# A change to a kernel

A Trainium2 kernel in Tile. Each change is traced through the code before it is run; then its result is given, and at the end why.

## The inputs

The reference program's inputs, by name, type and shape:

~~~text
x: float32 [8, 256, 256]
ctx_768: float32 [8, 120, 192]
L0_attn_in_proj_weight: float32 [768, 256]
L0_attn_in_proj_bias: float32 [768]
L0_attn_out_proj_weight: float32 [256, 256]
L0_attn_out_proj_bias: float32 [256]
L0_xattn_Wq: float32 [256, 256]
L0_xattn_bq: float32 [256]
L0_xattn_Wk: float32 [192, 256]
L0_xattn_bk: float32 [256]
L0_xattn_Wv: float32 [192, 256]
L0_xattn_bv: float32 [256]
L0_ffn_gate_w: float32 [256, 8]
L0_ffn_w1: float32 [8, 256, 1024]
L0_ffn_b1: float32 [8, 1024]
L0_ffn_w2: float32 [8, 1024, 256]
L0_ffn_b2: float32 [8, 256]
L1_attn_qw: float32 [256, 256]
L1_attn_kw: float32 [256, 256]
L1_attn_vw: float32 [256, 256]
L1_attn_ow: float32 [256, 256]
L1_xattn_w_q: float32 [256, 256]
L1_xattn_b_q: float32 [256]
L1_xattn_w_k: float32 [192, 256]
L1_xattn_b_k: float32 [256]
L1_xattn_w_v: float32 [192, 256]
L1_xattn_b_v: float32 [256]
L1_xattn_w_o: float32 [256, 256]
L1_xattn_b_o: float32 [256]
L1_ffn_gate_w: float32 [32, 256]
L1_ffn_w_gate_up: float32 [32, 256, 256]
L1_ffn_w_down: float32 [32, 128, 256]
L1_ffn_shared_w_gate_up: float32 [256, 256]
L1_ffn_shared_w_down: float32 [128, 256]
L2_attn_Wq: float32 [256, 256]
L2_attn_bq: float32 [256]
L2_attn_Wkd: float32 [256, 128]
L2_attn_bkd: float32 [128]
L2_attn_Wku: float32 [64, 512]
L2_attn_bku: float32 [512]
L2_attn_Wo: float32 [256, 256]
L2_attn_bo: float32 [256]
L2_xattn_W_d2v: float32 [256, 192]
L2_xattn_b_d2v: float32 [256]
L2_xattn_W_img: float32 [256, 256]
L2_xattn_b_img: float32 [256]
L2_xattn_W_txt: float32 [256, 256]
L2_xattn_b_txt: float32 [256]
L2_xattn_W_att0: float32 [128, 256]
L2_xattn_b_att0: float32 [128]
L2_xattn_W_att1: float32 [128, 256]
L2_xattn_b_att1: float32 [128]
L2_xattn_W_f1: float32 [1024, 512]
L2_xattn_b_f1: float32 [1024]
L2_xattn_W_f2: float32 [256, 1024]
L2_xattn_b_f2: float32 [256]
L2_ffn_Wq: float32 [512, 256]
L2_ffn_keys: float32 [4, 128, 2, 64]
L2_ffn_down_embed: float32 [4096, 256]
L2_ffn_up_embed: float32 [4096, 256]
L2_ffn_Wg: float32 [1024, 256]
L2_ffn_Wu: float32 [1024, 256]
L2_ffn_Wd: float32 [256, 1024]
L3_attn_in_proj_w: float32 [256, 512]
L3_attn_in_proj_b: float32 [512]
L3_attn_conv_w: float32 [256, 1, 3]
L3_attn_conv_b: float32 [256]
L3_attn_logit_a: float32 [256]
L3_attn_ssm_b: float32 [256]
L3_attn_ssm_c: float32 [256]
L3_attn_ssm_d: float32 [256]
L3_attn_out_proj_w: float32 [256, 256]
L3_attn_out_proj_b: float32 [256]
L3_attn_ln_w: float32 [256]
L3_attn_ln_b: float32 [256]
L3_xattn_Wq: float32 [256, 512]
L3_xattn_Wk: float32 [192, 512]
L3_xattn_Wv: float32 [192, 512]
L3_xattn_Wo: float32 [512, 256]
L3_xattn_bo: float32 [256]
L3_ffn_w1: float32 [256, 1024]
L3_ffn_b1: float32 [1024]
L3_ffn_w2: float32 [1024, 256]
L3_ffn_b2: float32 [256]
~~~

## The kernel

This version passes the check below. Parts that the changes do not touch are left out, as marked.

~~~python
import math
from contextlib import ExitStack
from itertools import chain
import numpy as np
import concourse.bass as bass
import concourse.tile as tile
from concourse import bass_isa, mybir
from concourse.masks import make_identity
F32 = mybir.dt.float32
BF16 = mybir.dt.bfloat16
I32 = mybir.dt.int32
U32 = mybir.dt.uint32
AF = mybir.ActivationFunctionType
ALU = mybir.AluOpType
AX = mybir.AxisListType
PSUM = bass.MemoryType.PSUM
P = 128
B, S, D = 8, 256, 256
NT = B * S // P
NTOK = B * S
# ... lines 21 to 33 left out
class Net:
    def __init__(self, ctx: ExitStack, tc: tile.TileContext, ins, out):
        self.tc, self.nc, self.ins, self.out = tc, tc.nc, ins, out
        nc = self.nc
        self.const = ctx.enter_context(tc.tile_pool(name="const", bufs=1))
# ... lines 39 to 41 left out
        self.ident = self.const.tile([P, P], F32, name="ident")
        make_identity(nc, self.ident)
        self.ones = self.const.tile([1, P], F32, name="ones")
        nc.gpsimd.memset(self.ones, 1.0)
        self.X = self.const.tile([P, NT, D], F32, name="X")
        self.xT = self.const.tile([P, 2, NTOK], F32, name="xT")
        self.xT4 = self.xT.rearrange("p c (t n) -> p c t n", n=P)
        for b in range(B):
            nc.sync.dma_start(
                self.X[:, 2 * b : 2 * b + 2, :],
# ... lines 52 to 55 left out
        self.consts = self.const.tile([P, ins["consts"].shape[1]], F32, name="consts")
        nc.scalar.dma_start(self.consts, ins["consts"])
        self.earlier = self.const.tile([P, P], BF16, name="earlier")
        nc.vector.tensor_copy(self.earlier, self.cst("earlier"))
        self.causal = self.const.tile([P, P], BF16, name="causal")
        nc.vector.tensor_scalar(self.causal, self.cst("later"), -1e30, None, ALU.mult)
        self.later_k = self.const.tile([P, P], BF16, name="later_k")
        nc.vector.tensor_scalar(self.later_k, self.cst("sooner"), -1e30, None, ALU.mult)
        self.other = self.const.tile([P, P], BF16, name="other")
        nc.vector.tensor_scalar(self.other, self.cst("other"), -1e30, None, ALU.mult)
        self.ident_bf = self.const.tile([P, P], BF16, name="ident_bf")
        nc.vector.tensor_copy(self.ident_bf, self.ident)
        self.ones_bf = self.const.tile([P, P], BF16, name="ones_bf")
        nc.gpsimd.memset(self.ones_bf, 1.0)
        self.ctxT = self.const.tile([P, 2, NCTX], F32, name="ctxT")
        nc.scalar.dma_start(self.ctxT, ins["ctxT"].rearrange("p (c n) -> p c n", c=2))
        self.gate1 = self.const.tile([P, 2, 32], F32, name="gate1")
        nc.scalar.dma_start(self.gate1, ins["l1f_gate"].rearrange("p (c n) -> p c n", c=2))
        self.avg = self.const.tile([P, 2, B], F32, name="avg")
        self.w_scale = self.const.tile([P, len(L2X)], F32, name="w_scale")
        self.half = self.const.tile([P, 2], F32, name="half")
        nc.gpsimd.memset(self.half, -0.5)
# ... lines 78 to 83 stand in the diff
    def col(self, name):
        o, n = LAYOUT.cols[name]
        return self.cols[:, o : o + n]
    def cst(self, name):
        o, n = LAYOUT.consts[name]
        return self.consts[:, o : o + n]
    def load(self, *specs, rows=(), flat=None, spare=0):
        self.wset ^= 1
        srcs = [self.ins[name] for name, _ in specs]
        brow = [LAYOUT.rows[name] for name in rows]
        total = sum(src.shape[1] for src in srcs) + sum(n for _, n in brow) + spare
        whole = self.wpool.tile([P, total], F32, name=f"w{self.wset}")
        out, o = [], 0
        for (name, kc), src in zip(specs, srcs):
# ... lines 98 to 101 left out
        for at, n in brow:
            self.nc.sync.dma_start(whole[0:1, o : o + n], self.ins["rows"][:, at : at + n])
            out.append(whole[0:1, o : o + n])
            o += n
        if spare:
            out.append(whole[:, o:])
        return (out, whole) if flat else out
    def mm(self, out, pairs, bias=None, m=P):
        last = len(pairs) - 1
        for n, (lhsT, rhs) in enumerate(pairs):
            self.nc.tensor.matmul(out, lhsT=lhsT, rhs=rhs, start=n == 0, stop=n == last and bias is None)
# ... lines 113 to 142 left out
    def transpose_into_xT(self, i0, step):
        nc = self.nc
        pt = self.ps_t.tile([P, 2, 2, P], F32, name="pt")
        for c in range(2):
            for j in range(2):
                nc.tensor.transpose(pt[:, c, j, :], self.X[:, i0 + j * step, c * P : (c + 1) * P], self.ident)
        nc.scalar.copy(self.xT4[:, :, i0 : i0 + step + 1 : step, :], pt)
    def finish(self, i0, step, z, last=False):
        self.finish_x(i0, step, z, last)
        if not last:
            self.transpose_into_xT(i0, step)
    def finish_x(self, i0, step, z, last=False):
        nc = self.nc
        mv, r = self.norm_stats(z, 2)
        for j in range(2):
            i = i0 + j * step
            nc.vector.tensor_scalar(
                self.X[:, i, :], z[:, j, :], mv[:, j, 0:1], r[:, j : j + 1], ALU.subtract, ALU.mult
            )
            if last:
                nc.sync.dma_start(self.out[i // 2, (i % 2) * P : (i % 2 + 1) * P, :], self.X[:, i, :])
    def start(self):
        nc = self.nc
        xg = self.xT.rearrange("p c (g n) -> p c g n", n=P)
        for b in range(B):
            pt = self.ps_t.tile([P, 2, 2, P], F32, name="pt")
            for c in range(2):
                for j in range(2):
                    nc.tensor.transpose(pt[:, c, j, :], self.X[:, 2 * b + j, c * P : (c + 1) * P], self.ident)
            src = pt.rearrange("p c j (a g) -> p c g (j a)", g=16)
            for c in range(2):
                (nc.vector.tensor_copy if c else nc.scalar.copy)(xg[:, c, :, 16 * b : 16 * b + 16], src[:, c])
    def load_l0_attn(self):
        return self.load(*((f"l0a_w{n}", 2) for n in "qkvo"), rows=("l0a_bv", "l0a_bout"))
    def l0_attn(self, w):
        nc = self.nc
        wq, wk, wv, wo, bv, bo = w
        rows = [slice(32 * r, 32 * r + 32) for r in range(4)]
        of = [slice(0, P), slice(P, 2 * P)]
        xs = self.xT.rearrange("p c (g n) -> p c g n", n=P)
        with ExitStack() as ctx:
            work, low, vps = self.attn16_pools(ctx, "a0", P, 2)
            pool = ctx.enter_context(self.tc.tile_pool(name="a0a", bufs=1))
            aT = pool.tile([P, 2, NTOK], F32, name="aT")
            bv, bo = self.everywhere(bv, work, "bv"), self.everywhere(bo, work, "bo")
            groups = aT.rearrange("p c (n g) -> p c g n", g=16)
            other = self.other.unsqueeze(1).to_broadcast([P, 4, P])
            q, k = {}, {}
            def pair(t):
                src = xs[:, :, 2 * t : 2 * t + 4, :]
                qv, kv = (work.tile([P, 2, 2, 512], F32, name=name) for name in ("qv", "kv"))
                self.project16(qv, wq, src, self.col("l0a_bq"), 512, "q")
                self.project16(kv, wk, src, self.col("l0a_bk"), 512, "k")
                for n in range(4):
                    pv = self.bank([P, 512])[:, :D]
                    self.mm(pv, [(src[:, c, n, :], wv[:, c, :]) for c in range(2)])
                    self.values16(vps[t // 2 % 2][:, n // 2, n % 2, :], pv, P, bv)
                for n in range(2):
                    q[t + n], k[t + n] = (v[:, :, :, n * S : (n + 1) * S] for v in (qv, kv))
            def largest(t, j):
                low5 = low[t % 2][:, j].rearrange("p m (r u w) -> p r m u w", u=2, w=16)
                self.four_banks(
                    [P, 4, P],
                    (lambda sc: sc, other),
                    lambda r: [
                        (2 * m + u, q[t][rows[r], u, m, of[j]], k[t][rows[r], u, m, of[j]])
                        for m in range(2) for u in range(2)
                    ],
                    lambda r, sc: nc.vector.tensor_reduce(low5[:, r, :, :, 0], sc, AX.X, ALU.max, negate=True),
                )
            def exps(t, m):
                e = work.tile([P, 4, 2, 2, P], F32, name="e0")
                self.four_banks(
                    [P, 4, P],
                    (lambda sc: sc, other),
                    lambda r: [
                        (2 * u + j, k[t][rows[r], u, m, of[j]], q[t][rows[r], u, m, of[j]])
# ... lines 220 to 238 left out
            def project_out(b):
# ... lines 240 to 242 left out
                po = self.bank([P, 2, D])
# ... lines 244 to 268 left out
    def project_T(self, dst, w, src, n, ps, bias=None, scale=1.0):
# ... lines 270 to 272 left out
        for m in range(dst.shape[1]):
            for o in range(0, n, 512):
                e = min(o + 512, n)
                pp = ps.tile([P, 512], F32, name="pp")
# ... lines 277 to 287 left out
    def l0_xattn(self, w):
        nc, tc = self.nc, self.tc
        wq, wk, wv, bv = w
        with (
            tc.tile_pool(name="x0", bufs=1) as pool,
            tc.tile_pool(name="x0w", bufs=3) as work,
            tc.tile_pool(name="x0p", bufs=2, space=PSUM) as ps,
# ... lines 295 to 301 left out
                pv = ps.tile([P, 512], F32, name="pp")
# ... lines 303 to 328 left out
                    pa = ps.tile([P, 512], F32, name="pp")
# ... lines 330 to 335 left out
        work = ctx.enter_context(tc.tile_pool(name=name + "w", bufs=2))
# ... lines 337 to 381 left out
    def largest16(self, qv, kv, low, sizes, causal):
        nc = self.nc
        rows = [slice(32 * r, 32 * r + 32) for r in range(4)]
        later = self.causal.unsqueeze(1)
# ... lines 386 to 422 left out
    def exps16(self, qv, kv, sizes, causal, work):
        nc = self.nc
        rows = [slice(32 * r, 32 * r + 32) for r in range(4)]
        later = self.later_k.unsqueeze(1)
# ... lines 427 to 448 left out
    def divided16(self, out, av, work, parts=1):
# ... lines 450 to 460 left out
        both = work.tile([P, 2 * P], F32, name="sides")
# ... lines 462 to 465 left out
    def sums16(self, b, e, vps, sizes, wo, bo, work, then=None):
        nc = self.nc
        last = len(sizes) - 1
# ... lines 469 to 486 left out
        def project_out():
            z = work.tile([P, 2, D], F32, name="z")
            po = self.bank([P, 2, D])
# ... lines 490 to 498 left out
    def attention16(self, project, low, vps, sizes, causal, wo, bo, work, then=None):
# ... lines 500 to 509 left out
        before = []
        for b in range(B):
# ... lines 512 to 514 left out
            here, e = self.exps16(q[b], k[b], sizes, causal, work)
# ... lines 516 to 531 left out
    def project16(self, dst, w, src, bias, n, kind):
# ... lines 533 to 538 left out
        for u in range(2):
            for m in range(2):
                own = self.cst(f"{kind}own{u}")
# ... lines 542 to 545 left out
                        both = self.tmp.tile([P, 1], F32, name="both")
# ... lines 547 to 549 left out
                    both = self.tmp.tile([P, 1], F32, name="both")
# ... lines 551 to 562 left out
    def l1_xattn(self, w):
        nc = self.nc
        wq, wk, wv, wo, bv, bo = w
        with ExitStack() as ctx:
            work, low, vps = self.attn16_pools(ctx, "x1", SC, 1)
            bv, bo = self.everywhere(bv, work, "bv"), self.everywhere(bo, work, "bo")
# ... lines 569 to 582 left out
            def choose(b):
                xd = self.xd1[1 + b * S : 1 + (b + 1) * S, :].rearrange("(t p) d -> p t d", p=P)
# ... lines 585 to 602 left out
                    total = self.w_sums[:, j : j + 1] if not a else work.tile([P, 1], F32, name="more")
# ... lines 604 to 613 left out
    def l2_attn(self, w):
        nc = self.nc
        wq, wkd, wku, wo, bku, bo = w
        with ExitStack() as ctx:
            work, low, vps = self.attn16_pools(ctx, "a2", P, 2)
            bku, bo = self.everywhere(bku, work, "bku"), self.everywhere(bo, work, "bo")
# ... lines 620 to 637 left out
    def l1_attn(self, w):
        nc = self.nc
        wq, wqs, wk, wks, wv, wo = w
        turn = self.consts[:, LAYOUT.consts["cos"][0] : LAYOUT.consts["sin"][0] + S]
        turn = turn.rearrange("p (c s) -> p c s", c=2).unsqueeze(2).to_broadcast([P, 2, 2, S])
        with ExitStack() as ctx:
            work, low, vps = self.attn16_pools(ctx, "a1", P, 2)
            def project(b, vp):
                xs = self.xT[:, :, b * S : (b + 2) * S]
                qv, kv = (work.tile([P, 2, 2, 512], F32, name=name) for name in ("qv", "kv"))
                for m in range(2):
                    for dst, ws, kind in ((kv, (wk, wks), "k"), (qv, (wq, wqs), "q")):
                        t = work.tile([P, 2, 2, S], F32, name="turned")
# ... lines 651 to 656 left out
                        for u in range(2):
                            nc.scalar.activation(
                                dst[:, u, m, :], t[:, 0], AF.Identity,
                                scale=self.cst(f"{kind}own{u}"),
# ... lines 661 to 691 left out
        before = pool.tile([P, NT + 1, E], BF16, name="before")
# ... lines 693 to 710 left out
    def in_dram(self, pool, dram):
        nc = self.nc
        xd = dram.tile([NTOK + 1, D], F32, name="xd")
# ... lines 714 to 721 left out
    def takers(self, place, group, K, pool, work, ps, keep):
# ... lines 723 to 728 left out
        own = pool.tile([P, NT, K, 2, n], BF16, name="own")
# ... lines 730 to 738 left out
                at = work.tile([P, places], BF16, name="at")
# ... lines 740 to 752 left out
    def gather_rows(self, out, table, index, rows=None):
        self.nc.gpsimd.indirect_dma_start(
            out=out,
            out_offset=None,
            in_=table,
            in_offset=bass.IndirectOffsetOnAxis(ap=index, axis=0),
            **({} if rows is None else dict(bounds_check=rows - 1, oob_is_err=False)),
        )
# ... lines 761 to 772 left out
    def l0_ffn(self, w):
        nc, tc = self.nc, self.tc
        (gate,) = w
        E, FC = 8, 8
        NB = NT + E - 1
        with (
            tc.tile_pool(name="f0", bufs=1) as pool,
            tc.tile_pool(name="f0w", bufs=3) as work,
            tc.tile_pool(name="f0d", bufs=1, space=bass.MemoryType.DRAM) as dram,
        ):
            with tc.tile_pool(name="f0r", bufs=1, space=PSUM) as ps:
# ... lines 784 to 804 left out
            xd = self.in_dram(pool, dram)
# ... lines 806 to 820 left out
            with tc.tile_pool(name="f0t", bufs=1, space=PSUM) as ps:
# ... lines 822 to 833 left out
            turns = [n // 2 + n % 2 * first for n in range(NB)]
            same = pool.tile([P, NB], F32, name="same")
# ... lines 836 to 843 left out
            with tc.tile_pool(name="f0p", bufs=2, space=PSUM) as ps:
                for turn, n in enumerate(turns):
# ... lines 846 to 853 left out
                    hT = work.tile([P, FC, P], F32, name="hT")
# ... lines 855 to 863 left out
                    py = ps.tile([P, D], F32, name="py")
# ... lines 865 to 885 left out
    def route1(self, E, K, C, gw, slot, pool, work, ps, keep):
# ... lines 887 to 902 left out
        before = pool.tile([P, NT + 1, E], BF16, name="before")
        nc.vector.memset(before[:, 0, :], 0.0)
        own = pool.tile([P, K, 2, NT, E], BF16, name="own")
# ... lines 906 to 934 left out
                at = work.tile([P, C], BF16, name="at", bufs=4)
# ... lines 936 to 961 left out
        nc.vector.tensor_tensor(gw, best[:, :, :K], best[:, :, 0:1].to_broadcast([P, NT, K]), ALU.subtract)
        nc.scalar.activation(gw, gw, AF.Exp)
        total = pool.tile([P, NT], F32, name="total")
        nc.vector.tensor_reduce(total, gw, AX.X, ALU.add)
        nc.vector.reciprocal(total, total)
        nc.vector.tensor_tensor(gw, gw, total.unsqueeze(2).to_broadcast([P, NT, K]), ALU.mult)
        return take.rearrange("p n b -> p (n b)")
    def l1_ffn(self, w):
        nc, tc = self.nc, self.tc
        E, K, C = 32, 4, 256
        DROP = E * C
        with (
            tc.tile_pool(name="f1", bufs=1) as keep,
            tc.tile_pool(name="f1w", bufs=3) as work,
            tc.tile_pool(name="f1d", bufs=1, space=bass.MemoryType.DRAM) as dram,
            ExitStack() as ctx,
        ):
# ... lines 979 to 983 left out
            slot = keep.tile([P, NT, K], U32, name="slot")
            xd = self.xd1
            nc.gpsimd.partition_all_reduce(self.w_scale, self.w_sums[:, : len(L2X)], P, bass_isa.ReduceOp.add)
            with (
                tc.tile_pool(name="f1q", bufs=1) as pool,
                tc.tile_pool(name="f1r", bufs=1, space=PSUM) as ps,
# ... lines 990 to 992 left out
            yd = dram.tile([DROP + 1, D], F32, name="yd")
# ... lines 994 to 996 left out
            with tc.tile_pool(name="f1p", bufs=2, space=PSUM) as ps:
                shT = pool.tile([P, NTOK], F32, name="shT")
                for o in range(0, NTOK, 256):
# ... lines 1000 to 1006 left out
                for e in range(E):
# ... lines 1008 to 1010 left out
                    wd = we[:, 2 * D :]
                    xeT = [self.gathered_T(xd, take[:, 2 * e + n : 2 * e + n + 1], work) for n in range(2)]
# ... lines 1013 to 1019 left out
                    hT = work.tile([P, 256], F32, name="hT")
                    self.silu_mul(hT, ph[:, 0, :], ph[:, 1, :], [P, 256], work)
                    py = ps.tile([P, 2, D], F32, name="py")
                    for n in range(2):
                        self.mm(py[:, n, :], [(hT[:, n * P : (n + 1) * P], wd)])
# ... lines 1025 to 1027 left out
                with tc.tile_pool(name="x2a", bufs=2, space=PSUM) as ps2:
                    self.prepare_l2_xattn(pool, ps2)
                for i in range(0, NT, 2):
                    z = work.tile([P, 2, D], F32, name="z")
                    for j in range(2):
                        t = i + j
                        po = ps.tile([P, 2, D], F32, name="py")
                        self.mm(po[:, 0, :], [(shT[:, t * P : (t + 1) * P], sd)])
                        acc = work.tile([P, D], F32, name="acc")
                        nc.vector.tensor_tensor(acc, po[:, 0, :], self.X[:, t, :], ALU.add)
                        for k in range(K):
                            y = work.tile([P, D], F32, name="yg", bufs=6)
                            self.gather_rows(y, yd, slot[:, t, k : k + 1])
# ... lines 1041 to 1045 left out
    def product_keys(self, qT, keys, work, ps):
        nc = self.nc
        H, K = 4, 8
        top = work.tile([P, 2, H, K], F32, name="top")
        top_i = work.tile([P, 2, H, K], U32, name="top_i")
        for half in range(2):
            r = slice(64 * half, 64 * half + 64)
            psim = ps.tile([P, 4, P], F32, name="pp")
# ... lines 1054 to 1056 left out
            nc.scalar.copy(sim, psim)
# ... lines 1058 to 1061 left out
            yield
        pairs = work.tile([P, H, K, K], F32, name="pairs", bufs=1)
        nc.vector.tensor_tensor(
            pairs,
            top[:, 0].unsqueeze(3).to_broadcast([P, H, K, K]),
            top[:, 1].unsqueeze(2).to_broadcast([P, H, K, K]),
            ALU.add,
        )
        best = work.tile([P, H, K], F32, name="best")
        best_i = work.tile([P, H, K], U32, name="best_i")
        for h in range(H):
# ... lines 1073 to 1075 left out
        yield
        which = work.tile([P, 2, H * K], I32, name="which")
        flat = best_i.rearrange("p h k -> p (h k)").bitcast(I32)
        nc.vector.tensor_single_scalar(which[:, 0, :], flat, 3, ALU.arith_shift_right)
        nc.vector.tensor_single_scalar(which[:, 1, :], flat, 7, ALU.bitwise_and)
        which_f = work.tile([P, 2 * H, K], F32, name="which_f")
        nc.vector.tensor_copy(which_f.rearrange("p a k -> p (a k)"), which.rearrange("p a k -> p (a k)"))
        top_f = work.tile([P, 2 * H, K], F32, name="top_f")
        nc.vector.tensor_copy(
            top_f.rearrange("p a k -> p (a k)"), top_i.rearrange("p a h k -> p (a h k)")
        )
        hit = work.tile([P, 2 * H, K, K], F32, name="hit", bufs=1)
        nc.vector.tensor_tensor(
            hit,
            self.cst("iota")[:, :K].unsqueeze(1).unsqueeze(1).to_broadcast([P, 2 * H, K, K]),
            which_f.unsqueeze(3).to_broadcast([P, 2 * H, K, K]),
            ALU.is_equal,
        )
# ... lines 1094 to 1104 stand in the diff
        total = work.tile([P, H], F32, name="total")
        nc.vector.tensor_reduce(total, prob, AX.X, ALU.add)
        nc.vector.reciprocal(total, total)
        nc.vector.tensor_tensor(prob, prob, total.unsqueeze(2).to_broadcast([P, H, K]), ALU.mult)
        past = work.tile([P, H, K], F32, name="past")
        nc.vector.scalar_tensor_tensor(
            past.rearrange("p h k -> p (h k)"), row, 4096.0, prob.rearrange("p h k -> p (h k)"), ALU.is_ge, ALU.mult
        )
# ... lines 1113 to 1127 stand in the diff
            attend = self.context_batches((wq, wk, wv, wo, bo), pool3, ps3)
            later = iter(())
            with (
                tc.tile_pool(name="f2", bufs=1) as pool,
# ... lines 1132 to 1138 stand in the diff
            w4 = self.load(("l3f_w1", 2), ("l3f_w2", 8), rows=("l3f_b2",))
            pool = ctx.enter_context(tc.tile_pool(name="f3", bufs=1))
            work = ctx.enter_context(tc.tile_pool(name="f3w", bufs=2))
            ps = ctx.enter_context(tc.tile_pool(name="f3p", bufs=2, space=PSUM))
            for _ in later:
# ... lines 1144 to 1150 stand in the diff
        NR, G = 4, 4
        table = self.ins["l2f_table"]
        rowbufs = [pool.tile([P, G, 2 * D], F32, name=f"rows{n}") for n in range(NR)]
        for n, t in enumerate(rowbufs):
            (nc.vector if n % 2 else nc.gpsimd).memset(t, 0.0)
        final = pool.tile([P, 2 * D], F32, name="final")
# ... lines 1157 to 1162 stand in the diff
                pp = ps.tile([P, 2, CH], F32, name="pp")
                for n in range(2):
                    self.mm(
                        pp[:, n, :],
                        [(wq[:, c, (m + n) * P : (m + n + 1) * P], self.xT[:, c, o : o + CH]) for c in range(2)],
                    )
                (nc.scalar.copy if m else nc.vector.tensor_copy)(qT[:, m : m + 2, :], pp)
            yield
# ... lines 1171 to 1178 stand in the diff
                state["routed"] = []
# ... lines 1180 to 1185 stand in the diff
            for f in range(FC):
                pp = ps.tile([P, 2, CH], F32, name="pp")
                for n, ww in enumerate((wg, wu)):
                    self.mm(
                        pp[:, n, :], [(ww[:, c, f * P : (f + 1) * P], self.xT[:, c, o : o + CH]) for c in range(2)]
                    )
                self.silu_mul(hT[:, f, :], pp[:, 0, :], pp[:, 1, :], [P, CH], work)
                if f % 2:
                    next(later, None)
# ... lines 1195 to 1203 stand in the diff
                nc.vector.scalar_tensor_tensor(rest, final[:, D:], at_end, self.X[:, i, :], ALU.mult, ALU.add)
# ... lines 1205 to 1231 stand in the diff
            self.finish(2 * b, 1, z)
        return batch
    def convolution_batches(self, w, pool, ps):
        nc = self.nc
        win, wout, bout, ln_w, ln_b = w
        bias = self.col("l3a_bin")
        decay = pool.tile([P, 2], F32, name="decay")
        nc.scalar.activation(decay, self.col("l3a_logit_a"), AF.Sigmoid)
        affine = pool.tile([P, 2, D], F32, name="affine")
        for n, row in enumerate((ln_w, ln_b)):
            pp = ps.tile([P, D], F32, name="s")
            nc.tensor.matmul(pp, lhsT=self.ones, rhs=row, start=True, stop=True)
            nc.scalar.copy(affine[:, n, :], pp)
        def batch(b):
            o = b * S
            oT = pool.tile([P, 2, S], F32, name="oT")
            for c in range(2):
                pp = ps.tile([P, 2, S], F32, name="s")
                for n, m in enumerate((2 + c, c)):
                    self.mm(
                        pp[:, n, :], [(win[:, k, m * P : (m + 1) * P], self.xT[:, k, o : o + S]) for k in range(2)]
                    )
                yield
                v = pool.tile([P, S], F32, name="v")
                nc.scalar.activation(v, pp[:, 0, :], AF.Silu, bias=bias[:, 2 + c : 3 + c])
                taps = [self.col(f"l3a_conv{k}")[:, c : c + 1] for k in range(3)]
                lv = pool.tile([P, S], F32, name="lv")
                nc.vector.tensor_scalar(lv, v, taps[1], self.col("l3a_conv_b")[:, c : c + 1], ALU.mult, ALU.add)
                nc.vector.scalar_tensor_tensor(lv[:, 1:], v[:, : S - 1], taps[0], lv[:, 1:], ALU.mult, ALU.add)
                nc.vector.scalar_tensor_tensor(lv[:, : S - 1], v[:, 1:], taps[2], lv[:, : S - 1], ALU.mult, ALU.add)
                yield
                bv = pool.tile([P, S], F32, name="bv")
                nc.scalar.activation(bv, lv, AF.Copy, scale=self.col("l3a_ssm_b")[:, c : c + 1])
                dv = pool.tile([P, S], F32, name="dv")
                nc.scalar.activation(dv, lv, AF.Copy, scale=self.col("l3a_ssm_d")[:, c : c + 1])
                yield
                h = pool.tile([P, S], F32, name="h")
                nc.vector.tensor_tensor_scan(
                    h, decay[:, c : c + 1].to_broadcast([P, S]), bv, 0.0, ALU.mult, ALU.add
# ... lines 1271 to 1273 left out
                yield
                nc.vector.scalar_tensor_tensor(oT[:, c, :], pp[:, 1, :], bias[:, c : c + 1], dv, ALU.add, ALU.mult)
            z = pool.tile([P, 2, D], F32, name="z3")
            po = ps.tile([P, 2, D], F32, name="s")
            for j in range(2):
                self.mm(
                    po[:, j, :], [(oT[:, c, j * P : (j + 1) * P], wout[:, c, :]) for c in range(2)], bias=bout
                )
            yield
            x = self.X[:, 2 * b : 2 * b + 2, :]
            nc.vector.tensor_tensor(z, po, x, ALU.add)
# ... lines 1285 to 1289 left out
            nc.vector.tensor_tensor(z, z, affine[:, 0:1, :].to_broadcast([P, 2, D]), ALU.mult)
            nc.vector.tensor_tensor(z, z, affine[:, 1:2, :].to_broadcast([P, 2, D]), ALU.add)
            nc.vector.tensor_tensor(z, z, x, ALU.add)
            yield
            self.finish(2 * b, 1, z)
            yield
        return batch
    def context_batches(self, w, pool, ps):
        nc = self.nc
        wq, wk, wv, wo, bo = w
# ... lines 1300 to 1302 left out
        half = [slice(0, HD), slice(HD, 2 * HD)]
        out_bias = pool.tile([P, D], F32, name="out_bias")
        pp = ps.tile([P, D], F32, name="s")
        nc.tensor.matmul(pp, lhsT=self.ones, rhs=bo, start=True, stop=True)
        nc.scalar.copy(out_bias, pp)
        def batch(b):
            z = pool.tile([P, 2, D], F32, name="z3")
            nc.vector.tensor_tensor(
                z, self.X[:, 2 * b : 2 * b + 2, :], out_bias.unsqueeze(1).to_broadcast([P, 2, D]), ALU.add
# ... lines 1312 to 1315 left out
            for m in range(4):
                self.mm(pk[:, m, :], [(wk[:, c, m * P : (m + 1) * P], ctxT[:, c, :]) for c in range(2)])
            pv = ps.tile([P, 512], F32, name="s")
            self.mm(pv[:SC], [(ctxT[:, c, :], wv[:, c, :]) for c in range(2)])
            yield
            nc.scalar.copy(kT, pk)
            nc.vector.tensor_copy(v1[:, :, :HD], pv[:SC].rearrange("p (h d) -> p h d", d=HD))
            qT = pool.tile([P, 4, S], F32, name="qT3")
            for m in range(0, 4, 2):
                pq = ps.tile([P, 2, S], F32, name="s")
                for n in range(2):
                    self.mm(
                        pq[:, n, :],
                        [
                            (wq[:, c, (m + n) * P : (m + n + 1) * P], self.xT[:, c, b * S : (b + 1) * S])
# ... lines 1331 to 1333 left out
                yield
                nc.scalar.mul(qT[:, m : m + 2, :], pq, HD**-0.5)
            for j in range(2):
# ... lines 1337 to 1345 left out
                yield
                es = []
                for r in range(2):
                    nm = pool.tile([P, 4], F32, name="nm", bufs=2)
                    nc.vector.tensor_reduce(nm, scs[r], AX.X, ALU.max, negate=True)
# ... lines 1351 to 1353 left out
                yield
                for r in range(2):
                    pt = self.ps_t.tile([P, 4, P], F32, name="pt")
                    for a in range(4):
                        nc.tensor.transpose(pt[:SC, a, :], es[r][:, a, :], self.ident)
                    eT = pool.tile([P, 4, P], F32, name="eT", bufs=2)
                    nc.scalar.copy(eT[:SC], pt[:SC])
                    yield
# ... lines 1362 to 1368 left out
                    nc.vector.tensor_tensor(
                        ctx4[:, r], av[:, :, :HD], inv.unsqueeze(2).to_broadcast([P, 4, HD]), ALU.mult
# ... lines 1371 to 1379 left out
                po = ps.tile([P, D], F32, name="s")
# ... lines 1381 to 1385 left out
    def fixed_point(self, w, pool, work, ps):
        nc = self.nc
        w1, w2, b2_row = w
        FC, T = 8, 256
# ... lines 1390 to 1394 left out
        for o in range(0, NTOK, T):
# ... lines 1396 to 1420 left out
            for j in range(2):
                po = ps.tile([P, D], F32, name="po")
# ... lines 1423 to 1435 left out
        nc.vector.tensor_reduce(m, parts, AX.X, ALU.max, apply_absolute_value=True)
# ... lines 1437 to 1456 left out
    def ternary(self, pool):
# ... lines 1458 to 1463 left out
        scale = self.w_scale
# ... lines 1465 to 1472 left out
        for j, (name, (o, kc, n, _)) in enumerate(where.items()):
# ... lines 1474 to 1483 left out
            out[name] = (q[:, o : o + kc * n].rearrange("p (c n) -> p c n", n=n), scale[:, j : j + 1])
# ... lines 1485 to 1495 left out
    def prepare_l2_xattn(self, pool, ps):
# ... lines 1497 to 1512 left out
        nc.vector.tensor_reduce(self.avg, img.rearrange("p c (b s) -> p c b s", s=SC), AX.X, ALU.add)
        nc.vector.tensor_scalar(self.avg, self.avg, 1.0 / SC, None, ALU.mult)
    def bit_linear_T(self, dst, qw, src, scale, bias, ps):
        nc = self.nc
        n = src.shape[2]
        for m in range(dst.shape[1]):
            for o in range(0, n, 512):
                e = min(o + 512, n)
                pp = ps.tile([P, 512], F32, name="pp")
                self.mm(
                    pp[:, : e - o], [(qw[:, c, m * P : (m + 1) * P], src[:, c, o:e]) for c in range(qw.shape[1])]
                )
                nc.vector.tensor_scalar(
                    dst[:, m, o:e], pp[:, : e - o], scale, bias[:, m : m + 1], ALU.mult, ALU.add
                )
    def l2_xattn(self, w):
        nc, tc = self.nc, self.tc
        FC = 8
        with (
            tc.tile_pool(name="x2", bufs=1) as pool,
            tc.tile_pool(name="x2w", bufs=2) as work,
        ):
            q, kvT, avg, b2_row = self.l2x_q, self.l2x_kvT, self.avg, self.l2x_b2
            fused = pool.tile([P, 2, NTOK], F32, name="fused")
            if True:
                with tc.tile_pool(name="x2a", bufs=3, space=PSUM) as ps:
                    qx, (s,) = self.quantized(q, self.xT, "x", pool, work, "txt")
                    self.bit_linear_T(fused, q["txt"][0], qx, s, self.col("l2x_b_txt"), ps)
                with tc.tile_pool(name="x2b", bufs=2, space=PSUM) as ps:
# ... lines 1542 to 1545 left out
            nc.vector.tensor_reduce(largest[:, 0:1], fused, AX.XY, ALU.max, apply_absolute_value=True)
            nc.vector.tensor_reduce(largest[:, 1:2], avg, AX.XY, ALU.max, apply_absolute_value=True)
            m = self.all_max(largest, pool, "cat")
            inv, (s1,) = self.step_of(m, [q["f1"][1]], pool, "cat")
            qf = pool.tile([P, 2, NTOK], BF16, name="q_act")
            for c in range(2):
                for o in range(0, NTOK, 512):
# ... lines 1553 to 1556 left out
            with (
                tc.tile_pool(name="x2c", bufs=3, space=PSUM) as ps,
                tc.tile_pool(name="x2h", bufs=1) as late,
            ):
                bias = late.tile([P, FC, B], F32, name="bias")
                for f in range(FC):
                    pa = ps.tile([P, 512], F32, name="pp")
# ... lines 1564 to 1567 left out
                def hidden(f, o):
                    pp = ps.tile([P, 512], F32, name="pp")
                    self.mm(pp, [(w1[:, c, f * P : (f + 1) * P], qf[:, c, o : o + 512]) for c in range(2)])
                    return pp
                top = late.tile([P, FC, B], F32, name="top")
                for o in range(0, NTOK, 512):
                    for f in range(FC):
                        b = o // S
                        nc.vector.tensor_reduce(
                            top[:, f, b : b + 2], hidden(f, o).rearrange("p (b s) -> p b s", s=S), AX.X, ALU.max
# ... lines 1578 to 1583 left out
                pp = ps.tile([P, 512], F32, name="pp")
                nc.tensor.matmul(pp[:, :D], lhsT=self.ones, rhs=b2_row, start=True, stop=True)
                nc.scalar.copy(b2, pp[:, :D])
                for o in range(0, NTOK, 512):
                    qh = work.tile([P, FC, 512], BF16, name="qh")
                    for f in range(FC):
                        pp = hidden(f, o)
                        h = work.tile([P, 512], F32, name="h")
                        for b in range(2):
                            n = o // S + b
                            nc.scalar.activation(
                                h[:, b * S : (b + 1) * S],
                                pp[:, b * S : (b + 1) * S],
                                AF.Relu,
                                bias=bias[:, f, n : n + 1],
                                scale=s1,
                            )
                        self.quantize(qh[:, f, :], h, inv, work)
                    for i in range(o // P, o // P + 4, 2):
                        z = work.tile([P, 2, D], F32, name="z")
                        nc.gpsimd.tensor_tensor(
                            z, self.X[:, i : i + 2, :], b2.unsqueeze(1).to_broadcast([P, 2, D]), ALU.add
                        )
                        for j in range(2):
                            t = (i + j) * P - o
                            po = ps.tile([P, D], F32, name="po")
# ... lines 1610 to 1615 stand in the diff
        nc.tensor.transpose(pt, kvb, self.ident)
        kv = work.tile([SC, P], F32, name="kv")
        nc.scalar.copy(kv, pt)
        sc = ps.tile([P, 2, SC], F32, name="sc")
        for j in range(2):
            o = b * S + j * P
            self.mm(sc[:, j, :], [(fused[:, c, o : o + P], kvb) for c in range(2)])
        mx = work.tile([P, 2], F32, name="mx")
        nc.vector.tensor_reduce(mx, sc, AX.X, ALU.max)
        e = work.tile([P, 2, SC], F32, name="e")
        nc.vector.tensor_tensor(e, sc, mx.unsqueeze(2).to_broadcast([P, 2, SC]), ALU.subtract)
        nc.scalar.activation(e, e, AF.Exp, scale=D**-0.5)
        total = work.tile([P, 2], F32, name="total")
        nc.vector.tensor_reduce(total, e, AX.X, ALU.add)
        nc.vector.reciprocal(total, total)
        nc.vector.tensor_tensor(e, e, total.unsqueeze(2).to_broadcast([P, 2, SC]), ALU.mult)
        pt = self.ps_t.tile([SC, 2, P], F32, name="pt")
        for j in range(2):
            nc.tensor.transpose(pt[:, j, :], e[:, j, :], self.ident)
        eT = work.tile([SC, 2 * P], F32, name="eT")
        nc.scalar.copy(eT, pt.rearrange("s j n -> s (j n)"))
        av = ps.tile([P, S], F32, name="av")
        self.mm(av, [(kv, eT)])
        mine = fused[:, :, b * S : (b + 1) * S]
        nc.vector.scalar_tensor_tensor(
            mine, av.unsqueeze(1).to_broadcast([P, 2, S]), 0.1, mine, ALU.mult, ALU.add
        )
class Layout:
    def __init__(self):
        self.rows, self.cols, self.consts = {}, {}, {}
LAYOUT = Layout()
# ... lines 1647 to 1661 left out
def rope():
    inv = 1.0 / np.float32(10000.0) ** (np.arange(0, 16, 2, dtype=np.float32) / np.float32(16))
    angle = np.arange(S, dtype=np.float32)[None] * inv.astype(np.float32)[:, None]
    angle = np.repeat(angle, 2, axis=0).astype(np.float64)
    sign = np.where(np.arange(16) % 2, 1.0, -1.0)[:, None]
    return [np.tile(t, (8, 1)).astype(np.float32) for t in (np.cos(angle), np.sin(angle) * sign)]
def layouts(inp):
# ... lines 1669 to 1671 left out
    win = g["L0_attn_in_proj_weight"].reshape(16, 3, 16, D).transpose(1, 0, 2, 3).reshape(3, D, D)
    bin_ = g["L0_attn_in_proj_bias"].reshape(16, 3, 16).transpose(1, 0, 2).reshape(3, D)
    for n, c in zip("qkv", win):
# ... lines 1675 to 1678 left out
    a["rows"] = pack(
        [
# ... lines 1681 to 1687 left out
            ("l3a_bout", g["L3_attn_out_proj_b"][None]),
            ("l3a_ln_w", g["L3_attn_ln_w"][None]),
            ("l3a_ln_b", g["L3_attn_ln_b"][None]),
            ("l3x_bo", g["L3_xattn_bo"][None]),
# ... lines 1692 to 1694 left out
        LAYOUT.rows,
    )
    a["cols"] = pack(
# ... lines 1698 to 1713 left out
        LAYOUT.cols,
# ... lines 1715 to 1751 left out
    a["consts"] = pack(
# ... lines 1753 to 1778 left out
        net.last = tap is None
# ... lines 1780 to 1792 left out
def kernel(**inputs):
# ... lines 1794 to 1797 left out
    for name, a in layouts(inputs).items():
        a = np.ascontiguousarray(a)
        arrays[f"in_{name}_dram"] = a
        ins[name] = nc.dram_tensor(
# ... lines 1802 to 1808 left out
~~~

## The check

Each version is built for the chip and then run in the instruction-level simulator with its race detector on. The run must end, and the outputs must be finite and agree with the reference within bounds. A version can fail by a data race, a semaphore race, a deadlock, NaN or inf, wrong values, a read of memory that it has not written, or a refusal by the build. The simulator fills memory that was never written with NaN and refuses most reads of bytes that still belong to an earlier tile. Tile gives a tile its slot at its first write; tiles of one tag take their slots in the order in which the code first writes them, while other ready work may be reordered; a deadlock over slots is found when the kernel is built. The race detector takes semaphore waits and drains, with what follows from them, as order. Queue order serves between TensorE's matmuls and transposes, except in the row-tile case below; on another engine it does not order a compute instruction's write after an earlier compute instruction's read, whatever the distance. It also counts as data races, when nothing orders them, two engines on one PSUM bank and 32-partition quadrant, reads included; two matmuls from different row tiles of one tiling mode into one bank and quadrant; and two Pool instructions in which different Q7 cores both read or both write the same 16 partitions, the cores being counted from each operand's start partition. A wait on an engine's compute instruction covers its earlier compute instructions. Most reads of SBUF or PSUM bytes last written under another tensor's name are refused, padding included.

## Change 1, to the kernel above

~~~diff
--- before.py
+++ after.py
@@ -78,6 +78,7 @@
         self.power = False
         dram = ctx.enter_context(tc.tile_pool(name="dram", bufs=1, space=bass.MemoryType.DRAM))
         self.xd1 = dram.tile([NTOK + 1, D], F32, name="xd1")
+        self.xd2 = dram.tile([NTOK, D], F32, name="xd2")
         self.one = self.const.tile([P, 1], F32, name="one")
         nc.gpsimd.memset(self.one, 1.0)
         self.wset = 0
@@ -1094,11 +1095,10 @@
         nc.vector.tensor_tensor(hit, hit, top_f.unsqueeze(2).to_broadcast([P, 2 * H, K, K]), ALU.mult)
         key = work.tile([P, 2, H * K], F32, name="key")
         nc.vector.tensor_reduce(key.rearrange("p a (h k) -> p (a h) k", k=K), hit, AX.X, ALU.add)
-        row = work.tile([P, H * K], F32, name="row")
+        picks = work.tile([P, 2, H * K], F32, name="picks")
+        row = picks[:, 0, :]
         nc.vector.scalar_tensor_tensor(row, key[:, 0, :], float(P), key[:, 1, :], ALU.mult, ALU.add)
-        index = work.tile([P, H * K], U32, name="index", bufs=4)
-        nc.vector.tensor_copy(index, row)
-        prob = work.tile([P, H, K], F32, name="prob", bufs=4)
+        prob = picks[:, 1, :].rearrange("p (h k) -> p h k", k=K)
         nc.vector.tensor_tensor(prob, best, best[:, :, 0:1].to_broadcast([P, H, K]), ALU.subtract)
         nc.scalar.activation(prob, prob, AF.Exp)
         yield
@@ -1113,15 +1113,30 @@
         nc.vector.tensor_tensor(prob, prob, past, ALU.subtract)
         last = work.tile([P, 1], F32, name="last", bufs=4)
         nc.vector.tensor_reduce(last, past, AX.XY, ALU.add)
-        return index, prob, last
+        yield
+        bands = [slice(32 * n, 32 * n + 32) for n in range(4)]
+        pp = ps.tile([P, 512], F32, name="pp")
+        turned = pp[:, : 2 * H * K].rearrange("p (a q g) -> p a q g", a=2, g=4)
+        by_k = picks.rearrange("p a (q k) -> p a q k", k=4)
+        for k in range(4):
+            for g in range(4):
+                nc.tensor.matmul(
+                    turned[bands[k], :, :, g], lhsT=self.ident[bands[g], bands[g]], rhs=by_k[bands[g], :, :, k],
+                    start=True, stop=True, skip_group_check=True,
+                )
+        index = work.tile([P, K, 4], U32, name="index", bufs=4)
+        nc.vector.tensor_copy(index, turned[:, 0])
+        weight = work.tile([P, K, 4], F32, name="weight", bufs=4)
+        nc.scalar.copy(weight, turned[:, 1])
+        return index, weight, last
     def l2_ffn(self, w):
         tc = self.tc
         with ExitStack() as ctx:
             w3 = self.load(
                 ("l3a_win", 2), ("l3a_wout", 2), *((f"l3x_w{n}", 4 if n == "o" else 2) for n in "qkvo"),
-                rows=("l3a_bout", "l3a_ln_w", "l3a_ln_b", "l3x_bo"),
+                rows=("l3a_bout", "l3a_ln_w", "l3a_ln_b", "l3x_bo"), spare=6 * D + 32,
             )
-            win, wout, wq, wk, wv, wo, bout, ln_w, ln_b, bo = w3
+            win, wout, wq, wk, wv, wo, bout, ln_w, ln_b, bo, spare = w3
             pool3 = ctx.enter_context(tc.tile_pool(name="a3", bufs=1))
             ps3 = ctx.enter_context(tc.tile_pool(name="a3p", bufs=2, space=PSUM))
             convolve = self.convolution_batches((win, wout, bout, ln_w, ln_b), pool3, ps3)
@@ -1132,7 +1147,7 @@
                 tc.tile_pool(name="f2w", bufs=2) as work,
                 tc.tile_pool(name="f2p", bufs=2, space=PSUM) as ps,
             ):
-                experts = self.expert_batches(w, pool, work, ps)
+                experts = self.expert_batches(w, spare, pool, work, ps)
                 for b in range(B):
                     experts(b, later)
                     later = chain(convolve(b), attend(b))
@@ -1144,7 +1159,7 @@
                 pass
             self.power = True
             self.fixed_point(w4, pool, work, ps)
-    def expert_batches(self, w, pool, work, ps):
+    def expert_batches(self, w, spare, pool, work, ps):
         nc = self.nc
         wq, keys, wg, wu, wd = w
         H, K, FC, CH = 4, 8, 8, 2 * P
@@ -1157,6 +1172,20 @@
         nc.sync.dma_start(final, table[4095:4096, :].to_broadcast([P, 2 * D]))
         junk = pool.tile([P, D], F32, name="junk")
         state = {"turn": 0}
+        bands = [slice(32 * n, 32 * n + 32) for n in range(4)]
+        own = spare[:, 6 * D :]
+        nc.vector.tensor_reduce(own, self.ident.rearrange("p (g t) -> p t g", t=32), AX.X, ALU.add)
+        turns = LAYOUT.consts["cos"][0]
+        halves = [spare[:, n * 2 * D : (n + 1) * 2 * D] for n in range(3)] + [self.consts[:, turns : turns + 2 * S]]
+        halves = [h.rearrange("p (g d) -> p g d", g=2) for h in halves]
+        def spread(i):
+            for n in range(2):
+                o = i * P + n * 2 * 32
+                for band in bands:
+                    nc.sync.dma_start(
+                        halves[i % 2 * 2 + n][band],
+                        self.xd2[o : o + 2 * 32, :].rearrange("(g t) d -> t g d", t=32),
+                    )
         def route(o, out):
             qT = work.tile([P, 4, CH], F32, name="qT", bufs=1)
             for m in range(0, 4, 2):
@@ -1171,8 +1200,8 @@
             for j in range(2):
                 out.append((yield from self.product_keys(qT[:, :, j * P : (j + 1) * P], keys, work, ps)))
                 yield
-        def dot(out, row, i):
-            nc.vector.scalar_tensor_tensor(junk, row, 1.0, self.X[:, i, :], ALU.mult, ALU.mult, accum_out=out)
+        def dot(out, row, x):
+            nc.vector.scalar_tensor_tensor(junk, row, 1.0, x, ALU.mult, ALU.mult, accum_out=out)
         def batch(b, later):
             o = b * CH
             if b == 0:
@@ -1180,6 +1209,8 @@
                 for _ in route(0, state["routed"]):
                     pass
             here, state["routed"] = state["routed"], []
+            for j in range(2):
+                spread(2 * b + j)
             if b + 1 < B:
                 later = chain(route(o + CH, state["routed"]), later)
             hT = work.tile([P, FC, CH], F32, name="hT", bufs=1)
@@ -1195,9 +1226,9 @@
             z = work.tile([P, 2, D], F32, name="z")
             for j in range(2):
                 i = 2 * b + j
-                index, prob, last = here[j]
+                index, weight, last = here[j]
                 at_end = work.tile([P, 1], F32, name="at_end")
-                dot(at_end, final[:, :D], i)
+                dot(at_end, final[:, :D], self.X[:, i, :])
                 nc.scalar.activation(at_end, at_end, AF.Silu)
                 nc.vector.tensor_tensor(at_end, at_end, last, ALU.mult)
                 rest = work.tile([P, D], F32, name="rest")
@@ -1205,27 +1236,31 @@
                 po = ps.tile([P, D], F32, name="po")
                 for f in range(FC):
                     nc.tensor.matmul(
-                        po, lhsT=hT[:, f, j * P : (j + 1) * P], rhs=wd[:, f, :], start=f == 0, stop=False
+                        po, lhsT=hT[:, f, j * P : (j + 1) * P], rhs=wd[:, f, :], start=f == 0, stop=False,
+                        skip_group_check=True,
                     )
-                for g in range(0, H * K, G):
+                for q in range(H * K // 4):
                     rows = rowbufs[state["turn"] % NR]
                     state["turn"] += 1
                     dots = work.tile([P, G], F32, name="dots", bufs=3)
-                    for k in range(G):
-                        self.gather_rows(rows[:, k, :], table, index[:, g + k : g + k + 1], 4096)
-                    for k in range(G):
-                        dot(dots[:, k : k + 1], rows[:, k, :D], i)
+                    for g in range(G):
+                        self.gather_rows(rows[:, g, :], table, index[:, q, g : g + 1], 4096)
+                    for g in range(G):
+                        dot(dots[:, g : g + 1], rows[:, g, :D], halves[i % 2 * 2 + g // 2][:, g % 2, :])
                     next(later, None)
                     nc.scalar.activation(dots, dots, AF.Silu)
-                    nc.vector.tensor_tensor(dots, dots, prob[:, g // K, g % K : g % K + G], ALU.mult)
-                    nc.vector.scalar_tensor_tensor(rest, rows[:, G - 1, D:], dots[:, G - 1 :], rest, ALU.mult, ALU.add)
+                    nc.vector.tensor_tensor(dots, dots, weight[:, q, :], ALU.mult)
+                    sel = work.tile([P, G, 32], F32, name="sel", bufs=3)
+                    nc.vector.tensor_tensor(
+                        sel, own.unsqueeze(1).to_broadcast([P, G, 32]), dots.unsqueeze(2).to_broadcast([P, G, 32]), ALU.mult
+                    )
                     next(later, None)
-                    for k in range(G - 1):
-                        diag = work.tile([P, P], F32, name="diag", bufs=4)
-                        nc.scalar.activation(diag, self.ident, AF.Copy, scale=dots[:, k : k + 1])
-                        nc.tensor.matmul(po, lhsT=diag, rhs=rows[:, k, D:], start=False, stop=g + k == H * K - 2)
-                        if k % 2:
-                            next(later, None)
+                    for g in range(G):
+                        nc.tensor.matmul(
+                            po[bands[g], :], lhsT=sel[:, g, :], rhs=rows[:, g, D:],
+                            start=False, stop=q == H * K // 4 - 1, skip_group_check=True,
+                        )
+                    next(later, None)
                 nc.vector.tensor_tensor(z[:, j, :], po, rest, ALU.add)
             for _ in later:
                 pass
@@ -1610,6 +1645,8 @@
                             self.mm(po, [(qh[:, f, t : t + P], w2[:, f, :]) for f in range(FC)])
                             nc.vector.scalar_tensor_tensor(z[:, j], po, s2, z[:, j], ALU.mult, ALU.add)
                         self.finish(i, 1, z)
+                        xd = self.xd2[i * P : (i + 2) * P, :].rearrange("(t p) d -> p t d", p=P)
+                        nc.sync.dma_start(xd, self.X[:, i : i + 2, :])
     def bit_attend(self, fused, kvb, b, work, ps):
         nc = self.nc
         pt = self.ps_t.tile([SC, P], F32, name="pt")
~~~

### Trace

1. Hunks in order.
- Init: adds DRAM tile `xd2` [2048, 256].
- `product_keys`, first hunk: `row` and `prob` become the two halves of the SBUF tile `picks` [128, 2, 32], with 2 bufs; the old `index` copy goes.
- `product_keys`, second hunk: a new PSUM tile of tag `pp` [128, 512], 16 matmuls from `ident` blocks into `turned`, a VectorE copy to `index` (U32), a ScalarE copy to `weight`.
- `l2_ffn`: the `w3` load gains `spare=6*D+32` = 1568 columns, handed to `expert_batches`.
- `expert_batches` setup: `own` = `spare[:, 1536:]`; `halves` = three 512-column pieces of `spare` plus the cos/sin columns of `consts`; `spread(i)` DMAs `xd2` into them.
- `dot` takes its operand directly; `batch` calls `spread` for both tiles.
- Expert loop: gathers by `index[:, q, g]`, a `sel` tile [128, 4, 32], four matmuls into `po[bands[g], :]` in place of the `diag` matmuls.
- `l2_xattn`: stores `X` into `xd2` after each `finish`.

2. Meaning of the 16 matmuls. With H*K = 32, `turned` is [128, a=2, q=8, g=4] over columns 0..63 of `pp`, and `by_k` is [128, 2, 8, 4]. The matmul (k, g) contracts over partitions 32g..32g+31 with a 32×32 identity block. It gives `turned[32k+t, a, q, g] = picks[32g+t, a, 4q+k]`. Partition 32k+t, slot g then holds pick 4q+k of token 32g+t. `index` and `weight` are [128, K=8, 4], which matches (q, g).

3. Tile positions and banks of those matmuls. `pp` is 512 fp32 = 2 KiB per partition, one bank. The Trainium skill, "TensorE: Matmul & The Clock Gate", states that the row tile follows the start partition of `lhsT`/`rhs` and the column tile follows the output's start partition. By hand:
- k=0, g=0: row tile 0, output partitions 0..31, columns 0, 4, ..., 60.
- k=0, g=1: row tile 32, output partitions 0..31, columns 1, 5, ..., 61.
- k=0, g=2 and g=3: row tiles 64 and 96, again quadrant 0.
- k=2, g=1: row tile 32, quadrant 2, directly after row tile 0 wrote quadrant 2.
- k=3, g=3: row tile 96, quadrant 3, after row tiles 0, 32 and 64 wrote there.

All 16 are K=32, M=32, so they share one tiling mode.

4. Does anything order (k=0, g=0) before (k=0, g=1)? Both are issued back to back on TensorE. Neither reads the other's output, no other engine's instruction lies between them, and no `yield` stands inside the loop. Tile gives two TensorE instructions on one bank queue order only, and the check says queue order does not serve across row tiles. The Trainium skill, "PSUM — Partial Sum Buffer", states that different row tiles may not write one bank at once, that software has to synchronise them, and that disjoint columns in one bank and quadrant still collide. `skip_group_check=True` by its name concerns accumulation groups and adds no wait in the printed lines. The older code spreads row tiles over banks through `four_banks` with `rows[r]`; the new loop puts all four into the single tile `pp`. This is the pair the check counts as a data race. It occurs in the first `route(0, ...)` at b=0, on every schedule.

5. The written-bits of the same loop. Each matmul has `start=True, stop=True`. It clears the bits of the bank in quadrant k, not the data, and overwrites its own 16 columns. Nothing accumulates afterwards, so the columns from earlier g keep their values. The readers touch columns 0..63 only, and all of them are written across the four g.

6. The two readers. `nc.vector.tensor_copy(index, turned[:, 0])` reads columns 0..31 and `nc.scalar.copy(weight, turned[:, 1])` reads columns 32..63 of one bank on all quadrants. These are two engines within one tensor, which Tile serialises by bank. Both engines may read PSUM, and the U32 destination is in SBUF. Row numbers up to 127·128+127 = 16383 are exact in fp32 when the identity product is exact.

7. `picks` with 2 bufs instead of 4. It is now last read by the matmuls inside the same `product_keys` call; `index`, `weight` and `last` keep `bufs=4`, two for `here` and two being routed. `past` reads `row` and `prob` before `prob` is reduced by `past`, as before.

8. Who writes `xd2`, `halves` and `own` first? `l2_xattn` stores rows i·128..(i+2)·128 for i = 0, 2, ..., 14, which covers all 2048 rows, after `finish_x` wrote `X`. The layer order is in lines left out. `spread(0)` reads rows 0..63 into `halves[0]` and 64..127 into `halves[1]`; `spread(15)` reads 1920..1983 into `halves[2]` and 1984..2047 into `halves[3]`. Each of the four bands gets [32, 2, 256], so partition 32k+t, slot g%2 holds token 32g+t, as `dot` needs. `halves[3]` is 2·S = 512 columns of `consts`, written through the `consts` tile itself, so Tile orders it after the reads of `turn` in `l1_attn`. That cos and sin lie adjacent follows from the slice `turn` takes. `own[p, t]` sums `ident[p, 32g+t]` over g, giving 1 where p%32 = t; it is written before the first `sel`.

9. Accumulation into `po`. `po` is [128, 256] fp32. The f=0 matmul has `start=True` on 128 partitions and sets the bits of columns 0..255 in all four quadrants. Each new matmul has `lhsT=sel[:, g, :]` [128, 32], starting at partition 0, so all share row tile 0 and differ only in column tile 32g. With `start=False` each adds `sum_k dots[32k+t, g]·rows[32k+t, g, D:]` to token 32g+t. For q = 0..7 and k = 0..3 this covers all 32 picks, so the removed `rest` update is not missed. Out-of-range gathers leave memset or older finite rows, and their weight is zeroed by `past`. Queue order serves here.

10. Build-time risks. The PSUM tag `pp` was already one bank in size ([P, 2, CH] = 512 fp32), so no bank is added. The new `pp` is written and read with no `yield` between, so it frees its slot without waiting on later work. SBUF gains 1568·4 = 6272 bytes in `whole` and 3·512 bytes for `sel`, and loses 4·512 for `diag`. The total cannot be formed from the printed lines. The tile positions match the operands' start partitions at 0/32/64/96. The Trainium skill does not say that a strided matmul output is refused, only that it is slower.

11. Weighing. The data flow, the first writes and the `po` accumulation close at the lines quoted. A refusal for space or for the strided output would come earlier but is not shown by the printed lines. The fault of step 4 is certain: four row tiles of one tiling mode write one bank and quadrant with queue order alone. The forecast is a data race at the second matmul of the `turned` loop in the first `product_keys` call.

Verdict before the run: it fails with a data race (chance of passing: 7 in 100).

### Result

The version failed with a data race.

~~~text
PsumBankConflict: PSUM bank conflict (core 0): PE WRITE(pp_14332) and the earlier PE WRITE(pp_14332) both use PSUM bank 4, partitions 0-31, and nothing orders them: the earlier instruction is PE instruction #7107 and engine PE is only synchronized with PE instructions through #7106. PSUM collision: two Tensor Engine matmuls from different row tiles (stationary operands at SBUF partitions 0 and 32, tiling mode 32x32) write the same PSUM bank quadrant (partitions 0-31 and 0-31) without ordering. The PE array runs different row tiles of one tiling mode concurrently; on trn2 this is NRT error 1004 (PSUM_COLLISION) at 4 or more fp32 columns per matmul and silently wrong sums at 1-2 columns.
Prior Instruction I-14333 :  PE Matmult wait:S[DVE_49]>=2498 out=[dt.float32@pp_14332_set:[[512, 32], [4, 16]]] in=[dt.float32@picks_14319_set:[[64, 32], [4, 16]], dt.float32@ident_67_set:[[128, 32], [1, 32]]] start_tensor_calc=True stop_tensor_calc=True tile_size=(32, 32) tile_position=(0, 0) 
Current Instruction I-14334 :  PE Matmult out=[dt.float32@pp_14332_set+1:[[512, 32], [4, 16]]] in=[dt.float32@picks_14319_set+2048:[[64, 32], [4, 16]], dt.float32@ident_67_set+4128:[[128, 32], [1, 32]]] start_tensor_calc=True stop_tensor_calc=True tile_size=(32, 32) tile_position=(32, 0) 
~~~

## Trying a fix

Step 4 found this: I-14333 is (k=0, g=0) at tile_position (0, 0), I-14334 is (k=0, g=1) at (32, 0), both in bank 4, partitions 0-31. The repair must remove the row tiling; contracting over all partitions with `ident[:, bands[g]]` keeps one bank and the same layout.

~~~diff
--- before.py
+++ after.py
@@ -1122,5 +1122,5 @@
             for g in range(4):
                 nc.tensor.matmul(
-                    turned[bands[k], :, :, g], lhsT=self.ident[bands[g], bands[g]], rhs=by_k[bands[g], :, :, k],
+                    turned[bands[k], :, :, g], lhsT=self.ident[:, bands[g]], rhs=by_k[:, :, :, k],
                     start=True, stop=True, skip_group_check=True,
                 )
~~~

All 16 matmuls now start at SBUF partition 0 with K=128 and M=32, so only column tiles differ and queue order serves. Column m of `ident[:, bands[g]]` has its single one at partition 32g+m, so the values stay the same; the other 96 rows add zeros, provided `picks` is finite. No tile grows. The remaining risks are the SBUF total with 1568 spare columns, and an ordering fault in `spread` or `po` that this race hid. Chance of passing: 80 in 100.

The patched version passed the check.

The run confirms that the row tiles were the fault and that no second one lay behind it under the check; the patched version was not run on a chip. The patch cures: every `turned` matmul contracts from partition 0, and the layout of `index` and `weight` stays. It gives up the overlap of four row tiles. The "must" above is too strict: a bank of its own for each row tile, or a wait between matmuls from different row tiles, would also remove the collision. The printed lines show no other place to mend, the `po` matmuls differing only in column tile.

## Why change 1 failed

The deciding rule stands in the check and in the message: queue order does not serve between two matmuls from different row tiles of one tiling mode into one bank and quadrant, disjoint columns included. The Trainium skill, "PSUM — Partial Sum Buffer", leaves that order to software. At 16 columns per matmul the message puts this at error 1004 (PSUM_COLLISION) on trn2, where the two overlap. Before the change `index` and `prob` were computed in SBUF, with no matmul between them and the gathers.

The trace in hindsight. The forecast was right. Steps 3 and 4 decided it, naming the pair that the message reports. Two side remarks are loose: step 7's "instead of 4" holds for `prob` but not for `row`, which had the pool's 2 bufs, and step 10's SBUF sum leaves out the changed tiles of `product_keys` and takes `whole` to be the largest tile of its tag. The patched version differs only in one line of this loop. For the check, its pass settles step 10's doubts on SBUF space and the strided output, still `turned[bands[k], :, :, g]`, and is in line with steps 6 and 9. Step 8 left the layer order open, as it rests on left-out lines; that cos and sin lie adjacent it took from the printed slice of `turn`. Step 4 read `skip_group_check` from its name and `four_banks` from its calls, its body being left out.

To carry over. When a change adds matmuls whose operands are slices of fewer than 128 partitions, list each one's operand start partition and its output bank and quadrant. Two different row tiles of one tiling mode on the same bank and quadrant collide even on disjoint columns, unless a wait or an explicit drain separates them.
